# A change to a kernel

A Trainium2 kernel in raw Bass. Each change is traced through the code before it is run; then its result is given, and at the end why.

## The inputs

From the reference program:

~~~python
kernel_name = 'mk_flamingo_gated_d2_seqx_r4_b8fdc7'
~~~

The reference program's inputs, by name, type and shape:

~~~text
x: float32 [2, 512, 1024]
ctx_4096: float32 [2, 1024, 1024]
g_xattn: float32 [2]
g_ffn: float32 [2]
L0_xattn_x1_scale: float32 [1]
L0_xattn_x1_zp: float32 [1]
L0_xattn_x2_scale: float32 [1]
L0_xattn_x2_zp: float32 [1]
L0_ffn_W_int: int32 [1024, 1024]
L0_ffn_scale_i32: int32 [1024, 16]
L0_ffn_bias: float32 [1024]
L1_xattn_Wq: float32 [1024, 1024]
L1_xattn_Wk: float32 [1024, 256]
L1_xattn_Wv: float32 [1024, 256]
L1_xattn_Wo: float32 [1024, 1024]
L1_ffn_weight_packed: int32 [1024, 512]
L1_ffn_scales: float16 [1024, 32]
~~~

## The kernel

This version passes the check below. Parts that the changes do not touch are left out, as marked.

~~~python
import concourse.bass as bass
from concourse import mybir
from contextlib import ExitStack
ACT = mybir.ActivationFunctionType
ALU = mybir.AluOpType
AX = mybir.AxisListType
F32 = mybir.dt.float32
F16 = mybir.dt.float16
I32 = mybir.dt.int32
P = 128
EPS = 1e-5
MAGIC = 12582912.0
# ... lines 13 to 17 left out
def build(nc, x, ctxt, g_xattn, g_ffn, x1s, x1z, x2s, x2z, W_int, scale_i32, bias, Wq, Wk, Wv, Wo,
          packed, scales4, out):
# ... lines 20 to 22 left out
    T = B * S // P
    TB = S // P
    KD = D // P
    U = B * SK // P
    NCH = U // TB
# ... lines 28 to 51 left out
    with ExitStack() as ctx:
# ... lines 53 to 119 left out
        praw = regD[:, 8192:16384].bitcast(I32).rearrange("p (w j) -> p w j", w=KD)
        w2T = regK[:, :].rearrange("p (k n) -> p k n", k=KD)
        wk_hi, wk_lo, wv_hi, wv_lo = [regK[:, 2048 * i:2048 * (i + 1)].rearrange("p (k n) -> p k n", k=KD)
# ... lines 123 to 147 left out
        names = """pool_gate act_gate small_in wsc_in sc4_in bias_in wkv0 wkv1 wkv2 wkv3
            cin0 cin1 cin2 cin3 win0 win1 x_in0 x_in1 x_in2 praw_in
            ident_ok ones_ok small_mm sc_ok zp_ok gates_ok consts_ok bias_ok
            wkv_hi wkv_lo
            ctx_tr ct_hi ct_lo ctx_hi ctx_lo cth0 cth1 ctl0 ctl1 cq_pool cq_done
            wd_prod wd_tr wd_hi_ok wd_lo_ok
            kv_mm k_hi k_lo v_ev k_st v_st
            ln1_stat ln1_sd ln1_aff ln1_u ln1_q ln1_ready xt1_ev0 xt1_ev1 c1_ok x_c1 c2_mm c2_ev x_c2
            ab_mm ab_ev
# ... lines 157 to 192 left out
        def _(sp):
# ... lines 194 to 202 left out
            def ctx_turn(u):
                n = DMA_TURNED.index(u)
                cols = bass.ds((u // TB % 2) * 512 + (u % TB) * P, P)
                if u >= 2 * TB:
                    sp.wait_ge(s["kv_mm"], 6 * (u // TB - 1))
                sp.wait_ge(s["ctx_hi"], n + 1)
                sp.dma_start_transpose(ctxT_hi[:, :, cols], nat_hi[n % 2]).then_inc(cth[n % 2], 16)
                sp.wait_ge(s["ctx_lo"], n + 1)
                sp.dma_start_transpose(ctxT_lo[:, :, cols], nat_lo[n % 2]).then_inc(ctl[n % 2], 16)
            def store_k(c):
                b, half = c // 2, c % 2
                tok = bass.ds(half * 512, 512)
                sp.wait_ge(s["k_lo"], 2 * c + 2)
                sp.dma_start(KH[b, :, tok].rearrange("(m p) n -> p m n", p=P), kq_hi[:, :, :]).then_inc(s["k_st"], 16)
                sp.dma_start(KL[b, :, tok].rearrange("(m p) n -> p m n", p=P), kq_lo[:, :, :]).then_inc(s["k_st"], 16)
            def store_v(c):
                b, half = c // 2, c % 2
                sp.wait_ge(s["v_ev"], TB * c + TB)
                vt = bass.ds(half * P, P)
                sp.dma_start(VS[b, :, :, vt].rearrange("g p n -> p g n"),
                             vtmp[:, :].rearrange("p (g n) -> p g n", g=NKV)).then_inc(s["v_st"], 16)
            def load_w(view, k, slot):
                sp.dma_start(wraw[:, slot, :], view[:, k, :]).then_inc(win[slot], 16)
            def xt1(t):
                sp.wait_ge(s["ln1_ready"], t + 1)
                sp.dma_start_transpose(xT_hi[:, :, bass.ts(t, P)], u16[t % 2]).then_inc(xt1_ev[t % 2], 16)
            def xt2(t):
                sp.wait_ge(s["ln2_ready"], t + 1)
                sp.dma_start_transpose(xT_hi[:, :, bass.ts(t, P)], r16s[t % 2]).then_inc(xt2_ev[t % 2], 16)
            def xt3(t):
                sp.wait_ge(s["y3_hi"], t + 1)
                sp.dma_start_transpose(xT_hi[:, :, bass.ts(t, P)], y3_hi[t]).then_inc(xt3_hi[XT3[t]], 16)
                sp.wait_ge(s["y3_lo"], t + 1)
                sp.dma_start_transpose(xTl[:, :, bass.ts(t, P)], y3_lo[t]).then_inc(xt3_lo[XT3[t]], 16)
            load_ctx(0)
            load_wkv(2)
            load_wkv(3)
            for u in range(1, TB):
                load_ctx(u)
            load_wkv(0)
            load_wkv(1)
            load_ctx(4)
            sp.dma_start(wscale[:, :, :], scale_i32.rearrange("(w p) b -> p w b", p=P)).then_inc(s["wsc_in"], 16)
            load_wint(0)
            load_ctx(5)
            sp.dma_start(X[:, 0:2, :], x_v[:, 0:2, :]).then_inc(x_in[0], 16)
            load_ctx(6)
            load_wint(1)
            load_ctx(7)
            def after_wd(w):
                sp.wait_ge(s["wd_tr"], 2 * w + 2)
                if w < KD - 2:
                    load_wint(w + 2)
                else:
                    load_w(wq_v, w - (KD - 2), w % 2)
            for c in range(NCH - 1):
                u = TB * (c + 1)
# ... lines 260 to 267 stand in the diff
                    sp.dma_start(X[:, 2:4, :], x_v[:, 2:4, :]).then_inc(x_in[1], 16)
                ctx_turn(u + 2)
                after_wd(2 * c)
                if u + TB < U:
                    load_ctx(u + TB + 1)
                store_v(c)
                ctx_turn(u + 3)
                if u + TB < U:
                    load_ctx(u + TB + 2)
                xt1(2 * c)
                if c == 1:
                    sp.dma_start(X[:, 4:6, :], x_v[:, 4:6, :]).then_inc(x_in[1], 16)
# ... lines 280 to 291 stand in the diff
            xt1(T - 2)
            after_wd(7)
            xt1(T - 1)
            store_k(NCH - 1)
            sp.wait_ge(xt1_ev[1], 16 * (T // 2))
            sp.dma_start(biasB, bias.partition_broadcast(P)).then_inc(s["bias_in"], 16)
            def next_wq(k):
                sp.wait_ge(s["wq_ok"], k - 1)
                load_w(wq_v, k, k % 2)
            xt2(0)
            next_wq(2)
            xt2(1)
            next_wq(3)
            for t in range(2, 6):
                xt2(t)
# ... lines 307 to 317 stand in the diff
                sp.dma_start(QH[b, bass.ts(blk, P), :], kq_hi[:, par, :]).then_inc(q_st[par], 16)
                sp.dma_start(QL[b, bass.ts(blk, P), :], kq_lo[:, par, :]).then_inc(q_st[par], 16)
            def w2_turn(w):
                sp.wait_ge(s["w2_unp"], w + 1)
                sp.dma_start_transpose(w2T[:, :, bass.ts(w, P)], w2b[w % 2]).then_inc(w2_tr[w % 2], 16)
            def next_wo(k):
                if k < 2:
                    sp.wait_ge(s["wq_ok"], KD - 1 + k)
                else:
                    sp.wait_ge(s["wo_ok"], k - 1)
                load_w(wo_v, k, k % 2)
            def stage(g, par):
                b, kv = g // NKV, g % NKV
                for piece, src in enumerate((QH, QH, QL)):
                    sp.dma_start(qst[par][HD * piece:HD * piece + HD, :].rearrange("d (h q) -> d h q", h=REP),
                                 src[b, bass.ts(kv, P), :].rearrange("(h d) q -> d h q", d=HD)).then_inc(stg[par], 16)
                for piece, src in enumerate((KH, KL, KH)):
# ... lines 335 to 346 stand in the diff
            sp.wait_ge(s["v_st"], 16 * NCH)
            sp.wait_ge(q_st[0], 32)
            stage(0, 0)
            w2_turn(2)
            store_q(0, 4, 0)
            w2_turn(3)
            next_wo(2)
            store_q(0, 5, 1)
            sp.wait_ge(q_st[1], 32)
            stage(1, 1)
            w2_turn(4)
            next_wo(3)
            store_q(0, 6, 0)
            w2_turn(5)
            store_q(0, 7, 1)
            w2_turn(6)
            next_wo(4)
            store_q(1, 0, 0)
            w2_turn(7)
            next_wo(5)
            store_q(1, 1, 1)
            store_q(1, 2, 0)
            next_wo(6)
            store_q(1, 3, 1)
            next_wo(7)
            store_q(1, 4, 0)
            def put_max(g, par):
                sp.wait_ge(s["mt_cp"], g + 1)
                for r in range(2):
                    sp.dma_start(qst[par][96 + r:97 + r, :], mT[r][:, :]).then_inc(mrow[par], 16)
            put_max(0, 0)
            for n in range(5, KD):
                store_q(1, n, n % 2)
            for par in range(2):
                sp.wait_ge(q_st[par], 32 * KD)
            def step(g, cur, nxt, far, more=True):
                if more:
                    if isinstance(g, int) and g == 0:
                        sp.wait_ge(s["w2_unp"], KD)
                    else:
                        sp.wait_ge(s["pv_mm"], KT * g)
                    stage(g + 2, far)
                put_max(g + 1, nxt)
            step(0, 0, 1, 2)
            with sp.Fori(0, (G - 4) // 3) as i:
                step(3 * i + 1, 1, 2, 0)
                step(3 * i + 2, 2, 0, 1)
                step(3 * i + 3, 0, 1, 2)
            step(G - 3, 1, 2, 0)
            step(G - 2, 2, 0, 1, more=False)
            def xt4(t):
                sp.wait_ge(s["y_hi"], t + 1)
                sp.dma_start_transpose(xT_hi[:, :, bass.ts(t, P)], y_hi).then_inc(s["xt4_hi"], 16)
                sp.wait_ge(s["y_lo"], t + 1)
# ... lines 401 to 410 left out
        def _(pool):
# ... lines 412 to 475 left out
            pool.wait_ge(s["ab_mm"], 4 * T)
# ... lines 477 to 516 left out
            def fold(g, half):
                pool.wait_ge(s["p_add"], NPAIR * g + 2 * half + 2)
                pool.sem_inc(s["pool_gate"], 1)
# ... lines 520 to 551 left out
        def _(act):
# ... lines 553 to 564 left out
                act.wait_ge(cin[u % TB], 16 * (u // TB + 1))
                if n >= 2:
                    act.wait_ge(cth[n % 2], 16 * (n // 2))
                    act.wait_ge(s["ctx_lo"], n - 1)
                nc.scalar.activation(nat_hi[n % 2], cx[:, u % TB, :], ACT.Copy).then_inc(s["ctx_hi"], 1)
            def turned_high(u, b0):
                n = PE_TURNED.index(u)
                cols = bass.ds((u // TB % 2) * 512 + (u % TB) * P, P)
                for h in range(2):
                    act.wait_ge(s["ctx_tr"], 2 * n + h + 1)
                    nc.scalar.activation(ctxT_hi[:, 4 * h:4 * h + 4, cols], bank4(b0 + h),
                                         ACT.Copy).then_inc(s["ct_hi"], 1)
            def wd_high(w):
                if w == 0:
                    act.wait_ge(s["wkv_lo"], 4)
                for h in range(2):
                    act.wait_ge(s["wd_tr"], 2 * w + h + 1)
                    nc.scalar.activation(wd_hi[:, 4 * h:4 * h + 4, bass.ts(w, P)], bank4(6 + h),
                                         ACT.Copy).then_inc(s["wd_hi_ok"], 1)
            def ln_sd(first, n, stat, at, ok):
                act.wait_ge(stat, at)
                nc.scalar.activation(sd[:, first:first + n], mv[:, first:first + n, 1], ACT.Sqrt,
                                     bias=EPSC).then_inc(ok, 1)
            def ln1_affine(t):
                act.wait_ge(s["ln1_aff"], t // 2 + 1)
                if t > 0:
                    act.drain()
                nc.scalar.activation(y[:, :], X[:, t, :], ACT.Relu, bias=bb[:, t:t + 1],
                                     scale=rr[:, t:t + 1]).then_inc(s["ln1_u"], 1)
            def ln1_out(t):
                act.wait_ge(s["ln1_q"], t + 1)
                if t >= 2:
                    act.wait_ge(xt1_ev[t % 2], 16 * (t // 2))
                nc.scalar.activation(u16[t % 2], y[:, :], ACT.Identity, bias=NMZ,
                                     accum_out=c1[:, t:t + 1]).then_inc(s["ln1_ready"], 1)
            def k_out(c, m, first):
                if not first:
                    act.wait_ge(s["k_st"], 32 * c)
                act.wait_ge(s["kv_mm"], 6 * c + m + 5)
                nc.scalar.activation(kq_hi[:, m, :], bank[4 + m], ACT.Copy, scale=1.0 / WS).then_inc(s["k_hi"], 1)
            def v_out(c, j, first):
                if not first:
                    act.wait_ge(s["v_st"], 16 * c)
                act.wait_ge(s["kv_mm"], 6 * c + j + 1)
                nc.scalar.activation(
                    vtmp[:, :].rearrange("p (g j d) -> p g j d", g=NKV, j=TB)[:, :, j, :],
                    bank[j][:, 0:KV].rearrange("p (g d) -> p g d", g=NKV), ACT.Copy,
                    scale=1.0 / WS).then_inc(s["v_ev"], 1)
            turned_high(0, 0)
            wkv_high(2)
            wkv_high(3)
            turned_high(1, 2)
            turned_high(2, 4)
            act.wait_ge(s["sc_ok"], 1)
            nc.scalar.activation(sc[:, 8:12], sc[:, 0:4], ACT.Tanh).then_inc(s["gates_ok"], 1)
# ... lines 620 to 627 stand in the diff
            def ln1_root(c):
                ln_sd(2 * c, 2, s["ln1_stat"], c + 1, s["ln1_sd"])
            def chunk(c, first=False):
                u = TB * (c + 1)
                turned_high(u, 6)
# ... lines 633 to 642 stand in the diff
                ln1_out(2 * c)
                k_out(c, 0, first)
                ln1_affine(2 * c + 1)
                wd_high(2 * c + 1)
                ln1_out(2 * c + 1)
                k_out(c, 1, first)
            for c in range(NCH - 1):
                chunk(c, first=(c == 0))
            c = NCH - 1
            v_out(c, 0, False)
            v_out(c, 1, False)
            wd_high(T - 2)
            v_out(c, 2, False)
            v_out(c, 3, False)
            ln1_root(c)
            k_out(c, 0, False)
            ln1_affine(T - 2)
            ln1_out(T - 2)
            ln1_affine(T - 1)
            for n in range(2 * B):
                c2_out(n)
            wd_high(T - 1)
            ln1_out(T - 1)
            k_out(c, 1, False)
            def ln2_deviation(t):
                act.wait_ge(s["ln2_stat"], t + 1)
                nc.scalar.activation(dev[t % 2], X[:, t, :], ACT.Identity, bias=mv[:, t, 0:1],
                                     scale=-1.0).then_inc(s["ln2_dev"], 1)
            def ln2_round(t):
                act.wait_ge(s["ln2_inv"], t + 1)
                nc.scalar.activation(dev[t % 2], dev[t % 2], ACT.Identity, bias=MAG, scale=ninv[:, t:t + 1])
                if t == 0:
                    act.wait_ge(xt1_ev[0], 16 * (T // 2))
                elif t == 1:
                    act.wait_ge(s["k_st"], 32 * NCH)
                else:
                    act.wait_ge(xt2_ev[t % 2], 16 * (t // 2))
                act.drain()
                nc.scalar.activation(r16s[t % 2], dev[t % 2], ACT.Identity, bias=NMAG).then_inc(s["ln2_q"], 1)
            def y3_out(t):
                act.wait_ge(s["ln3_aff"], t // 2 + 1)
                if t == 0:
                    act.wait_ge(s["v_st"], 16 * NCH)
                elif t >= 2:
                    act.wait_ge(s["y3_lo"], t - 1)
                nc.scalar.activation(ys[t % 2], X[:, t, :], ACT.Identity, bias=bb[:, t:t + 1], scale=rr[:, t:t + 1])
                act.drain()
                nc.scalar.activation(y3_hi[t], ys[t % 2], ACT.Copy).then_inc(s["y3_hi"], 1)
            def ln3_root(p):
                ln_sd(2 * p, 2, s["ln3_stat"], 2 * p + 2, s["ln3_sd"])
            def wq_high(k):
                act.wait_ge(win[k % 2], 16 * (N_WD // 2 + k // 2 + 1))
                nc.scalar.activation(wq_hi[:, k, :], wraw[:, k % 2, :], ACT.Copy, scale=WS).then_inc(s["wq_hi_ok"], 1)
            def wo_high(k):
                act.wait_ge(win[k % 2], 16 * ((N_WD + N_WQ) // 2 + k // 2 + 1))
                if k == 0:
                    act.wait_ge(xt3_hi[0], 16 * TB)
                    act.wait_ge(xt3_lo[0], 16 * TB)
                nc.scalar.activation(wo_hi[:, k, :], wraw[:, k % 2, :], ACT.Copy, scale=WS).then_inc(s["wo_hi_ok"], 1)
            ln2_deviation(0)
            wq_high(0)
            for t in range(T):
                ln2_round(t)
                if t == 5:
                    ln3_root(0)
                if t < T - 1:
                    ln2_deviation(t + 1)
                if t == 2:
                    ln_sd(0, TB, s["ln2_stat"], TB, s["ln2_sd"])
                if t < 5:
                    wq_high(t + 1)
                if t == 5:
                    y3_out(0)
                    y3_out(1)
                    wq_high(6)
                if t == 6:
                    ln_sd(TB, TB, s["ln2_stat"], T, s["ln2_sd"])
            ln3_root(1)
            y3_out(2)
            y3_out(3)
            wq_high(7)
# ... lines 724 to 729 stand in the diff
                if not first:
                    act.wait_ge(q_st[par], 32 * (KD // 2 * b + blk // 2))
                nc.scalar.activation(kq_hi[:, par, :], bank[4 + par], ACT.Copy, scale=1.0 / WS).then_inc(s["q_hi"], 1)
            y3_out(6)
            q_high(0, 0, 0, True)
            y3_out(7)
            q_high(0, 1, 1, True)
            for n in range(2, 2 * KD):
                q_high(n // KD, n % KD, n % 2)
                if n in WO_AFTER:
                    wo_high(WO_AFTER.index(n))
            def exps(g, kt, h, first):
                act.wait_ge(s["st_mm"], 32 * g + 4 * kt + h + 1)
                if h == 0 and not (first and kt < 4):
                    act.wait_ge(s["pv_mm"], KT * g + kt - 3)
                    act.wait_ge(s["p_add"], NPAIR * g + kt // 2 - 1)
                nc.scalar.activation(probs[:, kt % 4, h, :], bank[4 + h % 2], ACT.Exp,
                                     scale=SCALE).then_inc(s["exp_ok"], 1)
            def o_high(g):
                act.wait_ge(s["o_ready"], g + 1)
                nc.scalar.activation(xT_hi[:, g % NKV, bass.ds((g // NKV) * S, S)], o_sb,
                                     ACT.Copy).then_inc(s["o_hi"], 1)
            def acc_out(g):
                act.wait_ge(s["pv_mm"], KT * (g + 1))
                if not (isinstance(g, int) and g == 0):
                    act.wait_ge(s["o_ready"], g)
                else:
                    act.wait_ge(s["w2_unp"], KD)
                nc.scalar.activation(acc_sb, bank[6], ACT.Copy).then_inc(s["acc_ev"], 1)
            def att(g, n=2):
                for kt in range(KT):
                    for h in range(REP):
                        exps(g, kt, h, n == 0)
                        if kt == 0 and h == 1 and n >= 1:
                            acc_out(g - 1)
                    if kt == 4 and n >= 2:
                        o_high(g - 2)
            att(0, 0)
            att(1, 1)
            with act.Fori(2, G) as g:
                att(g)
            o_high(G - 2)
            acc_out(G - 1)
            o_high(G - 1)
            def y_high(t, first=False):
                act.wait_ge(s["ln4_ready"], t + 1)
                if first:
                    act.wait_ge(s["o_lo"], G)
                else:
                    act.wait_ge(s["xt4_hi"], 16 * t)
                nc.scalar.activation(y_hi, y[:, :], ACT.Copy).then_inc(s["y_hi"], 1)
                if first:
                    act.wait_ge(s["c1_ok"], 1)
                nc.scalar.activation(X[:, t, :], X[:, t, :], ACT.Identity,
                                     bias=c1[:, bass.ds(t, 1)]).then_inc(s["x_c1"], 1)
# ... lines 785 to 788 left out
        def _(dve):
# ... lines 790 to 806 left out
            def consts():
                dve.wait_ge(s["gates_ok"], 1)
                v.tensor_tensor(AL, TX0, S1, ALU.mult)
                v.tensor_scalar(NZ1, Z1, -1.0, ZC, ALU.mult, ALU.add)
                v.tensor_scalar(NZ2, Z2, -1.0, ZC, ALU.mult, ALU.add)
                v.tensor_scalar(BE, TF0, 1.0 / WS, None, ALU.mult)
                v.tensor_scalar(GA, TX1, 1.0 / WS, None, ALU.mult)
                v.tensor_scalar(NBE, TF0, -0.5 / WS, None, ALU.mult)
                d()
                v.tensor_tensor(AL, AL, S2, ALU.mult)
                v.tensor_tensor(KZZ, NZ1, NZ2, ALU.mult)
                d()
                v.tensor_tensor(NZ1A, NZ1, AL, ALU.mult)
                v.tensor_tensor(NZ2A, NZ2, AL, ALU.mult)
                v.tensor_tensor(KZZ, KZZ, AL, ALU.mult)
                d()
                v.tensor_scalar(KZZ, KZZ, float(D), None, ALU.mult).then_inc(s["consts_ok"], 1)
            def wkv_low(n):
                hi, lo = (wk_hi, wv_hi)[n // 2], (wk_lo, wv_lo)[n // 2]
                part = slice(4 * (n % 2), 4 * (n % 2) + 4)
                dve.wait_ge(s["wkv_hi"], (n + 2) % 4 + 1)
                v.scalar_tensor_tensor(out=lo[:, part, :], in0=wkv_raw[:, n, :].rearrange("p (k n) -> p k n", k=4),
                                       scalar=WS, in1=hi[:, part, :], op0=ALU.mult,
                                       op1=ALU.subtract).then_inc(s["wkv_lo"], 1)
# ... lines 831 to 838 left out
            def turned_low(u, b0):
                n = PE_TURNED.index(u)
                cols = bass.ds((u // TB % 2) * 512 + (u % TB) * P, P)
                for h in range(2):
                    dve.wait_ge(s["ct_hi"], 2 * n + h + 1)
                    v.tensor_tensor(ctxT_lo[:, 4 * h:4 * h + 4, cols], bank4(b0 + h),
                                    ctxT_hi[:, 4 * h:4 * h + 4, cols], ALU.subtract).then_inc(s["ct_lo"], 1)
# ... lines 846 to 851 left out
            def ctx_round(u):
                dve.wait_ge(s["cq_pool"], u + 1)
                v.tensor_scalar(r2[:, u, :], cx[:, u % TB, :], MAGIC, MAGIC + ZC, ALU.add,
                                ALU.subtract).then_inc(s["cq_done"], 1)
# ... lines 856 to 869 left out
                v.tensor_scalar(nhalf[:, c], mv[:, c, 1], EPS, -0.5, ALU.add, ALU.mult)
                dve.wait_ge(ok, at)
                v.reciprocal(rr[:, c], sd[:, c])
                d()
                v.tensor_tensor(ra[:, c], rr[:, c], rr[:, c], ALU.mult)
                d()
                v.tensor_tensor(ra[:, c], ra[:, c], nhalf[:, c], ALU.mult)
                d()
                v.scalar_tensor_tensor(out=rr[:, c], in0=ra[:, c], scalar=1.5, in1=rr[:, c], op0=ALU.add, op1=ALU.mult)
                d()
            def root(n=1):
                r, ve, nh, a = (rs[:, 2 * i:2 * i + n] for i in range(4))
                d()
                v.tensor_scalar(ve, mv[:, 0:n, 1], EPS, None, ALU.add)
                d()
                v.tensor_scalar(a.bitcast(I32), ve.bitcast(I32), 1, None, ALU.logical_shift_right)
                v.tensor_scalar(nh, ve, -0.5, None, ALU.mult)
                d()
                v.tensor_scalar(r.bitcast(I32), a.bitcast(I32), -1.0, float(RSQRT_SEED), ALU.mult, ALU.add)
                for _ in range(3):
                    d()
                    if n == 1:
                        v.scalar_tensor_tensor(out=a, in0=r, scalar=nh, in1=r, op0=ALU.mult, op1=ALU.mult)
                    else:
                        v.tensor_tensor(a, r, r, ALU.mult)
                        d()
                        v.tensor_tensor(a, a, nh, ALU.mult)
                    d()
                    v.scalar_tensor_tensor(out=r, in0=a, scalar=1.5, in1=r, op0=ALU.add, op1=ALU.mult)
                d()
            def normalize(t, i=0, dst=y[:, :]):
                return v.tensor_scalar(dst, X[:, t, :], mv[:, i, 0:1], rs[:, i:i + 1], ALU.subtract, ALU.mult)
            def ln1_affine(c):
                p = slice(2 * c, 2 * c + 2)
                root_of(2 * c, 2, s["ln1_sd"], c + 1)
                v.tensor_scalar(rr[:, p], rr[:, p], IS1, None, ALU.mult)
                d()
                v.scalar_tensor_tensor(out=bb[:, p], in0=mv[:, p, 0], scalar=-1.0, in1=rr[:, p], op0=ALU.mult,
                                       op1=ALU.mult)
                d()
                v.tensor_scalar(bb[:, p], bb[:, p], Z1, None, ALU.add).then_inc(s["ln1_aff"], 1)
            def ln1_round(t):
                dve.wait_ge(s["ln1_u"], t + 1)
                v.tensor_scalar(y[:, :], y[:, :], 255.0, MAGIC, ALU.min, ALU.add).then_inc(s["ln1_q"], 1)
            def k_low(c, m):
                dve.wait_ge(s["k_hi"], 2 * c + m + 1)
                v.scalar_tensor_tensor(out=kq_lo[:, m, :], in0=bank[4 + m], scalar=1.0 / WS, in1=kq_hi[:, m, :],
                                       op0=ALU.mult, op1=ALU.subtract).then_inc(s["k_lo"], 1)
            zero_points()
            turned_low(0, 0)
            wkv_low(2)
            wkv_low(3)
            turned_low(1, 2)
            ctx_round(0)
# ... lines 924 to 943 stand in the diff
                wd_scale(2 * c + 1)
                if c == 0:
                    dve.wait_ge(x_in[0], 16)
                else:
                    dve.wait_ge(x_in[1], 16 * c)
                ln1_stats(c)
                ln1_affine(c)
                ctx_low(u + 2)
                ctx_round(u + 1)
                ln1_round(2 * c)
                ctx_low(u + 3)
                ctx_round(u + 2)
                k_low(c, 0)
                ln1_round(2 * c + 1)
                wd_low(2 * c + 1)
# ... lines 959 to 964 stand in the diff
            c = NCH - 1
            wd_low(T - 2)
            wd_scale(T - 1)
            dve.wait_ge(s["x_in2"], 16)
            ln1_stats(c)
            ln1_affine(c)
            k_low(c, 0)
            ln1_round(T - 2)
            ln1_round(T - 1)
            wd_low(T - 1)
            k_low(c, 1)
            def bias_scale():
                dve.wait_ge(s["bias_in"], 16)
                v.tensor_scalar(biasB, biasB, TF0, None, ALU.mult).then_inc(s["bias_ok"], 1)
                d()
            def ab_out(i):
                kind, t = AB_OPS[i]
                if kind == "a":
                    dve.wait_ge(s["x_c2"], t + 1)
                else:
                    dve.wait_ge(s["bias_add"], t + 1)
                for h in range(2):
                    dve.wait_ge(s["ab_mm"], 2 * i + h + 1)
                    half = X[:, t, h * H2:(h + 1) * H2]
                    v.scalar_tensor_tensor(out=half, in0=bank[AB[i % 3][h]], scalar=AL if kind == "a" else sB[:, t:t + 1],
                                           in1=half, op0=ALU.mult, op1=ALU.add).then_inc(s["ab_ev"], 1)
                d()
            def a_out(t):
                ab_out(AB_OPS.index(("a", t)))
            def a_stats(t):
                stats(t, t).then_inc(s["ln2_stat"], 1)
            def b_out(t):
                ab_out(AB_OPS.index(("b", t)))
                stats(t, t).then_inc(s["ln3_stat"], 1)
            def ln2_reduce(t):
                dve.wait_ge(s["ln2_dev"], t + 1)
                v.tensor_reduce(am_p[:, t:t + 1], dev[t % 2], AX.X, ALU.max, apply_absolute_value=True)
                d()
                v.tensor_scalar(step_p[:, t:t + 1], am_p[:, t:t + 1], 1e-8 * EPS ** 0.5, 1.0 / 127.0, ALU.max, ALU.mult)
                d()
                v.tensor_scalar(ra_p[:, t:t + 1], step_p[:, t:t + 1], -1.0, None, ALU.mult)
                d()
                v.reciprocal(ninv[:, t:t + 1], ra_p[:, t:t + 1]).then_inc(s["ln2_inv"], 1)
            def newton(c, ok, at):
                dve.wait_ge(ok, at)
                v.reciprocal(rr[:, c], sd[:, c])
                d()
                v.tensor_tensor(ra_p[:, c], rr[:, c], rr[:, c], ALU.mult)
                d()
                v.scalar_tensor_tensor(out=ra[:, c], in0=mv[:, c, 1], scalar=EPS, in1=ra_p[:, c], op0=ALU.add,
                                       op1=ALU.mult)
                d()
            def ln2_clip(t):
                dve.wait_ge(s["ln2_q"], t + 1)
# ... lines 1019 to 1085 left out
            def unpack(w, first=False):
                v.tensor_scalar(nib[:, 0, :], praw[:, w, :], 15, None, ALU.bitwise_and)
                v.tensor_scalar(nib[:, 1, :], praw[:, w, :], 4, 15, ALU.logical_shift_right, ALU.bitwise_and)
# ... lines 1089 to 1119 left out
            dve.wait_ge(s["praw_in"], 16)
# ... lines 1121 to 1179 left out
                                           op1=ALU.add).then_inc(s["f_ev"], 1)
            o_out(0)
            o_out(1)
            for n in range(2):
                invert(G - 1, n)
            dve.wait_ge(s["o_ready"], G)
            ln4(0, True)
            with dve.Fori(0, T - 2) as t:
                o_out(t + 2)
                ln4(t + 1)
            f_out(0)
            ln4(T - 1)
            for t in range(2):
                f_out(1 + t)
            with dve.Fori(3, T) as t:
                f_out(t)
        @block.tensor
        def _(pe):
            pe.wait_ge(s["ident_ok"], 1)
            def turn32(src, b0, done):
                for h in range(2):
                    for k in range(4):
                        m = pe.transpose(bank[b0 + h][:, k * P:(k + 1) * P], src[:, (4 * h + k) * P:(4 * h + k + 1) * P],
                                         id32[:, :])
                    m.then_inc(done, 1)
            def ctx_turn(u, b0):
                pe.wait_ge(cin[u % TB], 16 * (u // TB + 1))
                if u == TB - 1:
                    pe.wait_ge(s["sc_ok"], 1)
                elif u == TB:
                    pe.wait_ge(s["ct_lo"], 2 * TB)
                elif u > TB:
                    pe.wait_ge(s["wd_lo_ok"], 4 * (u // TB - 1))
                turn32(cx[:, u % TB, :], b0, s["ctx_tr"])
            def wd_turn(w):
                pe.wait_ge(s["wd_prod"], w + 1)
                if w > 0:
                    pe.wait_ge(s["wd_lo_ok"], 2 * w)
                if w % 2 == 0 and w < KD - 2:
                    pe.wait_ge(s["ct_lo"], 2 * (TB + 1 + w // 2))
                turn32(wraw[:, w % 2, :], 6, s["wd_tr"])
            def three(dst, whi, wlo, xhi, xlo, between=lambda j: None):
                for k in range(KD):
                    if k in (2, 4, 6):
                        between(k // 2)
                    pe.matmul(dst, whi(k), xhi(k), start=(k == 0), stop=False)
                    pe.matmul(dst, whi(k), xlo(k), start=False, stop=False)
                    m = pe.matmul(dst, wlo(k), xhi(k), start=False, stop=(k == KD - 1))
                return m
            def v_proj(c, j):
                u = TB * c + j
                if u in PE_TURNED:
                    pe.wait_ge(s["ct_lo"], 2 * PE_TURNED.index(u) + 2)
                else:
                    n = DMA_TURNED.index(u)
# ... lines 1235 to 1249 stand in the diff
                elif m == 0:
                    pe.wait_ge(s["wkv_lo"], 4)
                t0 = (c % 2) * 512
                three(bank[4 + m], lambda k: wk_hi[:, k, m * P:(m + 1) * P], lambda k: wk_lo[:, k, m * P:(m + 1) * P],
                      lambda k: ctxT_hi[:, k, bass.ds(t0, 512)],
                      lambda k: ctxT_lo[:, k, bass.ds(t0, 512)]).then_inc(s["kv_mm"], 1)
            def c2_sum(n):
                if n == 0:
                    pe.wait_ge(s["cq_done"], U)
                pe.wait_ge(s["v_ev"], U - TB + n + 1)
                for k in range(KD):
                    m = pe.matmul(bank[n], ones16[:, :],
# ... lines 1262 to 1271 stand in the diff
            v_proj(0, 1)
            ctx_turn(3, 6)
# ... lines 1274 to 1290 stand in the diff
                        c2_sum(n)
                wd_turn(2 * c + 1)
                k_proj(c, 1)
            def stage_ab(i):
                kind, t = AB_OPS[i]
                if i in (0, 2):
                    pe.wait_ge(s["c2_ev"], i + 2)
                elif i == 1:
                    pe.wait_ge(s["k_lo"], 2 * NCH)
                if kind == "b" and t == 0:
                    pe.wait_ge(s["wd_lo_ok"], 2 * KD)
                if kind == "a":
                    pe.wait_ge(xt1_ev[t % 2], 16 * (t // 2 + 1))
                else:
                    pe.wait_ge(xt2_ev[t % 2], 16 * (t // 2 + 1))
                for h in range(2):
                    cols = slice(h * H2, (h + 1) * H2)
                    if i >= 3:
                        pe.wait_ge(s["ab_ev"], 2 * i + h - 5)
                    for k in range(KD):
                        x_k = xT_hi[:, k, t * P:(t + 1) * P]
                        if kind == "a":
                            m = pe.matmul(bank[AB[i % 3][h]], x_k, r2[:, (t // TB) * KD + k, cols], start=(k == 0),
                                          stop=(k == KD - 1))
                        else:
                            pe.matmul(bank[AB[i % 3][h]], x_k, wd_hi[:, k, cols], start=(k == 0), stop=False)
                            m = pe.matmul(bank[AB[i % 3][h]], x_k, wd_lo[:, k, cols], start=False, stop=(k == KD - 1))
                    m.then_inc(s["ab_mm"], 1)
            for i in range(2 * T):
                stage_ab(i)
            def max_scores(g, par, n, slot=None):
                slot = n % 2 if slot is None else slot
                if not isinstance(n, int) or n >= 2 or not isinstance(g, int) or g > 0:
                    pe.wait_ge(s["mx_red"], ITEMS * g + n - 1)
                for half in range(2):
                    max_half(par, n, slot, half)
            def max_half(par, n, slot, half):
                m = pe.matmul(mpair[slot][:, half, :], qst[par][0:96, bass.ds(n * P, P)],
                              kst[par][0:96, half * 512:(half + 1) * 512], start=True, stop=True)
                if half == 1:
                    m.then_inc(s["mx_mm"], 1)
            def q_proj(b, blk, par, first=False, between=lambda j: None):
                if first:
                    pe.wait_ge(s["ab_ev"], 4 * T - 4)
                else:
                    pe.wait_ge(s["q_lo"], KD * b + blk - 1)
                three(bank[4 + par], lambda k: wq_hi[:, k, bass.ts(blk, P)], lambda k: wq_lo[:, k, bass.ts(blk, P)],
                      lambda k: xT_hi[:, k, b * S:(b + 1) * S],
                      lambda k: xTl[:, k, b * S:(b + 1) * S], between).then_inc(s["q_mm"], 1)
            pe.wait_ge(s["wq_ok"], KD)
            pe.wait_ge(xt3_hi[0], 16 * TB)
            pe.wait_ge(xt3_lo[0], 16 * TB)
            for blk in range(KD):
                q_proj(0, blk, blk % 2, blk < 2)
# ... lines 1345 to 1351 left out
            def q1_step(n):
                items = Q1_ITEMS[n]
                def between(j):
                    if j == 1 and len(items) == 3:
                        max_scores(*items[1][:1], *items[1])
                    if j == 3 and len(items) > 1:
                        if items[-1] == (1, 1):
                            pe.wait_ge(s["mt_cp"], 1)
                        max_scores(*items[-1][:1], *items[-1])
                    if j == 3 and n == 5:
                        turn_max(0, 0)
# ... lines 1363 to 1365 left out
                q_proj(1, n, n % 2, between=between)
# ... lines 1367 to 1494 left out
~~~

## The check

Each version is built for the chip and then run in the instruction-level simulator with its race detector on. The run must end, and the outputs must be finite and agree with the reference within bounds. A version can fail by a data race, a semaphore race, a deadlock, NaN or inf, wrong values, a read of memory that it has not written, or a refusal by the build. The simulator fills memory that was never written with NaN and refuses most reads of bytes that still belong to an earlier tile.

## Change 1, to the kernel above

~~~diff
--- before.py
+++ after.py
@@ -260,8 +260,6 @@
                 ctx_turn(u + 1)
                 if c > 0:
                     store_k(c - 1)
-                if c > 0:
-                    after_wd(2 * c - 1)
                 if u + TB < U:
                     load_ctx(u + TB)
                 if c == 0:
@@ -280,12 +278,12 @@
                     sp.dma_start(scale4[:, :, :], scales4.rearrange("(w p) b -> p w b", p=P)).then_inc(s["sc4_in"], 16)
                 if u + TB < U:
                     load_ctx(u + TB + 3)
+                after_wd(2 * c + 1)
                 xt1(2 * c + 1)
             for i in range(2):
                 sp.wait_ge(cth[i], 16 * len(DMA_TURNED[i::2]))
                 sp.wait_ge(ctl[i], 16 * len(DMA_TURNED[i::2]))
             sp.dma_start(X[:, 6:8, :], x_v[:, 6:8, :]).then_inc(s["x_in2"], 16)
-            after_wd(5)
             store_k(NCH - 2)
             after_wd(6)
             store_v(NCH - 1)
@@ -307,11 +305,7 @@
                 next_wq(t + 2)
             xt2(6)
             xt2(7)
-            for t in range(6):
-                xt3(t)
-            sp.wait_ge(s["ab_mm"], 4 * T)
-            sp.dma_start(praw[:, :, :], packed.rearrange("(w p) j -> p w j", p=P)).then_inc(s["praw_in"], 16)
-            for t in range(6, T):
+            for t in range(T):
                 xt3(t)
             def store_q(b, blk, par):
                 sp.wait_ge(s["q_lo"], KD * b + blk + 1)
@@ -335,12 +329,12 @@
                     sp.dma_start(kst[par][HD * piece:HD * piece + HD, :],
                                  src[b, bass.ts(kv, HD), :]).then_inc(stg[par], 16)
                 sp.dma_start(vst[par], VS[b, kv, :, :]).then_inc(stg[par], 16)
-            next_wo(0)
-            next_wo(1)
             store_q(0, 0, 0)
             store_q(0, 1, 1)
+            next_wo(0)
             w2_turn(0)
             store_q(0, 2, 0)
+            next_wo(1)
             w2_turn(1)
             store_q(0, 3, 1)
             sp.wait_ge(s["k_st"], 32 * NCH)
@@ -620,8 +614,9 @@
             turned_high(3, 6)
             wkv_high(0)
             wkv_high(1)
-            act.wait_ge(s["consts_ok"], 1)
             def c2_out(n):
+                if n == 0:
+                    act.wait_ge(s["consts_ok"], 1)
                 act.wait_ge(s["c2_mm"], n + 1)
                 nc.scalar.activation(c2[:, n // 2, (n % 2) * H2:(n % 2 + 1) * H2], bank[n], ACT.Copy,
                                      scale=NZ1A).then_inc(s["c2_ev"], 1)
@@ -633,10 +628,10 @@
                 ctx_high(u + 1)
                 v_out(c, 0, first)
                 v_out(c, 1, first)
+                v_out(c, 2, first)
                 wd_high(2 * c)
                 ctx_high(u + 2)
                 ln1_root(c)
-                v_out(c, 2, first)
                 ln1_affine(2 * c)
                 v_out(c, 3, first)
                 ctx_high(u + 3)
@@ -724,6 +719,9 @@
             ln3_root(2)
             y3_out(4)
             y3_out(5)
+            act.wait_ge(s["ab_mm"], 4 * T)
+            act.sem_inc(s["act_gate"], 1)
+            act.dma_start(praw[:, :, :], packed.rearrange("(w p) j -> p w j", p=P)).then_inc(s["praw_in"], 16)
             ln3_root(3)
             def q_high(b, blk, par, first=False):
                 act.wait_ge(s["q_mm"], KD * b + blk + 1)
@@ -924,20 +922,21 @@
             turned_low(2, 4)
             ctx_round(1)
             turned_low(3, 6)
-            consts()
             wkv_low(0)
             ctx_round(2)
             wkv_low(1)
-            ctx_round(3)
+            turned_low(4, 6)
             dve.wait_ge(s["wsc_in"], 16)
             wd_scale(0)
+            ctx_round(3)
             def ln1_stats(c):
                 stats(2 * c, 2 * c)
                 stats(2 * c + 1, 2 * c + 1).then_inc(s["ln1_stat"], 1)
                 d()
             def chunk(c):
                 u = TB * (c + 1)
-                turned_low(u, 6)
+                if c > 0:
+                    turned_low(u, 6)
                 ctx_low(u + 1)
                 ctx_round(u)
                 wd_low(2 * c)
@@ -959,6 +958,8 @@
                 wd_scale(2 * c + 2)
                 ctx_round(u + 3)
                 k_low(c, 1)
+                if c == 0:
+                    consts()
                 d()
             for c in range(NCH - 1):
                 chunk(c)
@@ -1235,15 +1236,18 @@
                     pe.wait_ge(cth[n % 2], 16 * (n // 2 + 1))
                     pe.wait_ge(ctl[n % 2], 16 * (n // 2 + 1))
                 if u == 0:
-                    pe.wait_ge(s["wkv_lo"], 2)
+                    pe.wait_ge(s["wkv_lo"], 1)
                 if c > 0:
                     pe.wait_ge(s["v_ev"], TB * (c - 1) + j + 1)
                 elif j >= 2:
                     pe.wait_ge(s["ct_lo"], 2 * j)
+                def between(i):
+                    if u == 0 and i == 2:
+                        pe.wait_ge(s["wkv_lo"], 2)
                 t0 = (c % 2) * 512
                 three(bank[j][:, 0:KV], lambda k: ctxT_hi[:, k, bass.ds(t0 + j * P, P)],
                       lambda k: ctxT_lo[:, k, bass.ds(t0 + j * P, P)], lambda k: wv_hi[:, k, :],
-                      lambda k: wv_lo[:, k, :]).then_inc(s["kv_mm"], 1)
+                      lambda k: wv_lo[:, k, :], between).then_inc(s["kv_mm"], 1)
             def k_proj(c, m):
                 if c > 0:
                     pe.wait_ge(s["k_lo"], 2 * (c - 1) + m + 1)
@@ -1262,10 +1266,10 @@
                                   r2[:, KD * (n // 2) + k, (n % 2) * H2:(n % 2 + 1) * H2], start=(k == 0),
                                   stop=(k == KD - 1))
                 m.then_inc(s["c2_mm"], 1)
+            ctx_turn(0, 0)
             pe.wait_ge(s["ones_ok"], 1)
             pe.wait_ge(s["small_in"], 96)
             pe.matmul(bank[6][:, 0:8], ones_row, small_row, start=True, stop=True).then_inc(s["small_mm"], 1)
-            ctx_turn(0, 0)
             ctx_turn(1, 2)
             v_proj(0, 0)
             ctx_turn(2, 4)
@@ -1274,17 +1278,22 @@
             v_proj(0, 2)
             ctx_turn(4, 6)
             v_proj(0, 3)
-            for c in range(NCH):
+            k_proj(0, 0)
+            wd_turn(0)
+            k_proj(0, 1)
+            wd_turn(1)
+            for c in range(1, NCH):
                 last = c == NCH - 1
-                if 0 < c < NCH - 1:
+                v_proj(c, 0)
+                if not last:
                     ctx_turn(TB * (c + 1), 6)
-                if c > 0:
-                    v_proj(c, 0)
-                    v_proj(c, 1)
-                wd_turn(2 * c)
-                if c > 0:
-                    v_proj(c, 2)
-                    v_proj(c, 3)
+                v_proj(c, 1)
+                if last:
+                    wd_turn(2 * c)
+                v_proj(c, 2)
+                if not last:
+                    wd_turn(2 * c)
+                v_proj(c, 3)
                 k_proj(c, 0)
                 if last:
                     for n in range(2 * B):
~~~

### Trace

1. The diff, hunk by hunk.
- SP chunk loop: `after_wd(2c-1)` goes from the head of chunk c, and `after_wd(2c+1)` is added before `xt1(2c+1)`. The late `after_wd(5)` goes. Touches `wraw`, `win`, `wd_tr`.
- SP: the `ab_mm` wait and the `praw` load leave, and xt3 runs 0..7 in one loop.
- SP: `next_wo(0)` and `next_wo(1)` move behind some `store_q` and `w2_turn`.
- ACT: the `consts_ok` wait moves into `c2_out(0)`. `v_out(c,2)` moves before `wd_high(2c)`. The `praw` load enters after `y3_out(5)`, with an `act_gate` increment.
- DVE: `consts()` moves to the end of chunk 0, `turned_low(4,6)` into the prologue, `ctx_round(3)` behind `wd_scale(0)`.
- PE: `wkv_lo` is waited at 1, then at 2 inside `v_proj(0,0)`. `ctx_turn(0,0)` precedes the small matmul. Chunk loop reordered.

2. Sizes. Column ranges of 512 and T=8 give TB=4, KD=8, U=16, NCH=4. PE-turned chunks are 0,1,2,3,4,8,12; the other nine go by DMA.

3. SP `after_wd`, c=0. `sp.wait_ge(s["wd_tr"], 2 * w + 2)` with w=1 needs 4. PE `wd_turn(1)` needs `wd_prod`>=2 and `wd_lo_ok`>=2. `wd_scale(1)` reads slot 1 from the prologue's `load_wint(1)`, and `wd_low(0)` precedes it on DVE. Nothing there waits for `xt1(1)`. Chunk 1: `wd_scale(3)` needs `load_wint(3)`, now issued at the end of chunk 0. Chunk 2: `after_wd(5)` issues `load_wint(7)`, so w=0..7 are each served once: 0..5 in the loop, 6 and 7 in the tail. A slot is reloaded only after both transposes of its old contents.

4. Does the new SP order close a cycle? `load_ctx(11)` in chunk 0 presumably needs `ctx_round(7)`, which follows `wd_scale(2)`; that needs `load_wint(2)` from `after_wd(0)`, earlier on SP. `store_k(0)` in chunk 1 needs `k_low(0,1)`, which needs no later SP work. `ln1_out(2)` waits for `xt1(0)`, already issued. No cycle shows.

5. PE and ACT, chunk 0. PE now runs `k_proj(0,0)`, `wd_turn(0)`, `k_proj(0,1)`, `wd_turn(1)`. ACT wants v_out 0,1,2, `wd_high(0)`, v_out 3, `k_out(0,0)`, `wd_high(1)`, `k_out(0,1)`. PE's first-chunk projections wait for no eviction of an earlier projection, so PE runs ahead. `kv_mm` still counts v0..v3,k0,k1 as 1..6, matching `6 * c + j + 1` and `6 * c + m + 5`.

6. Chunk 1: `v_proj(1,0)` needs `ct_lo`>=10 and `v_ev`>=1. `ctx_turn(8,6)` needs `wd_lo_ok`>=4, the end of `wd_low(1)` in DVE chunk 0. ACT's `turned_high(8,6)` then runs, DVE's `turned_low` brings `ct_lo` to 12, and `wd_turn(2)` asks for 2*(4+1+1)=12. `v_out(1,2)` precedes `wd_high(2)`, and PE puts `v_proj(1,2)` before `wd_turn(2)`. Its DMA-turned chunk 6 was issued in SP chunk 0. In the last chunk PE keeps v1, `wd_turn(6)`, v2, as ACT's unchanged tail wants.

7. Banks 6 and 7: could two tenants overlap? ctx_turn(4) waits `ct_lo`>=8; `wd_turn(0)` waits 10; `wd_turn(1)` waits `wd_lo_ok`>=2; `ctx_turn(8)` waits 4; `wd_turn(2)` waits 12; `wd_turn(4)` waits 14. Each follows the DVE read that ends the previous tenancy. The small matmul in bank 6 is followed by `ctx_turn(3,6)` under `sc_ok`. `ctx_turn(0,0)` has banks 0 and 1, unused before. Bank 0 is then reused by `v_proj(0,0)` under `ct_lo`>=2.

8. ctxT halves. `turned_high(8)` overwrites columns 0..127, which PE read in v/k_proj(0). Those precede `ctx_turn(8,6)` on PE, and the Trainium skill's TensorE page has matmuls complete in program order. For 12 the readers are v/k_proj(1), also earlier.

9. `v_proj(0,0)`: the first DVE increment of `wkv_lo` is `wkv_low(2)`, k parts 0..3 of wv. `between(2)` runs at k=4, where `pe.wait_ge(s["wkv_lo"], 2)` covers parts 4..7 from `wkv_low(3)`. The hi halves are covered because each `wkv_low` waits on `wkv_hi`. The group's start flag stays on k=0.

10. DVE prologue: can `turned_low(4,6)` hang? It needs `turned_high(4,6)`, PE `ctx_turn(4,6)`, `load_ctx(4)` and `ct_lo`>=8, all available after `turned_low(3,6)`. SP's `load_ctx(7)` presumably waits on `ctx_round(3)`; that needs `wsc_in` and `load_wint(0)`, both issued earlier on SP. ACT reaches `turned_high(4,6)` because the `consts_ok` wait no longer stands before it; left there it would have blocked.

11. `consts()` late: who reads its results? Printed: `c2_out` with `NZ1A`, behind `consts_ok`; `ab_out` with `AL`, later on DVE. `ln1_affine` uses `IS1` and `Z1`, not written in `consts`. `EPSC` and `NMZ` are not written there either, and ACT's uses follow DVE semaphores. Any Pool readers and the body of `wd_scale` are left out. Inside `consts` its own `d()` calls separate dependent steps, and a `d()` follows it.

12. `praw` on ACT. `ab_mm` gets two increments per op over 16 ops, so 32=4*T. Could ACT stall PE? `stage_ab(15)` needs `ab_ev`>=26 and 27, DVE work on op 12, and `xt2(7)`, whose `ln2_round(7)` is already past on ACT. Nothing later on ACT is needed: `ln3_root(3)` itself needs all eight stats.

13. Is the destination free? `praw` covers `regD[:, 8192:16384]`; its other tenants are not printed. The old load waited for `ab_mm` 32 plus the waits of xt3(0..5), but not for those transposes' completion. The new one keeps `ab_mm` and drops y3_lo>=6 and y3_hi>=6. The layout that would make that matter is left out. DMA from ACT is legal, and a plain copy beside SP transposes needs no serialization.

14. The removed SP wait: xt3(6) and xt3(7) overwrite xT columns read by b ops. They wait `y3_hi`>=7 and 8, and ACT reaches those only after its own `ab_mm` wait. `store_q` follows `q_lo`, later still.

15. `act_gate` gains one increment. No other use of it is printed; `fold` shows the same wait-then-increment pattern on Pool.

16. `next_wo(0)` follows `store_q(0,1)`; `wo_high(0)` comes at n>=2 on ACT, after both of the q_high calls it needs. `next_wo(1)` sits behind `w2_turn(0)` and `store_q(0,2)`. Could `wo_high(1)` block the unpack that `w2_turn(0)` needs? Only if DVE unpacked tile 0 after wo work for k=1; that order is left out. Slot reuse still follows `wq_ok` 7 and 8.

17. Forecast: no fault is met on the printed lines. The riskiest new access is the `praw` write from ACT, closed by `act.wait_ge(s["ab_mm"], 4 * T)`. The remaining risk lies in hidden Pool waits on `consts_ok` or `act_gate`, and the DVE order around unpack. A pass is expected.

Verdict before the run: it passes the check (chance of passing: 82 in 100).

### Result

The version passed the check. It also gave the right result on a Trainium2 chip.

## Why change 1 passed

A near version deadlocked:

~~~text
DeadlockException: Deadlock detected!
simulate(): machine quiescent with 8 timeline(s) still parked — deadlock:
  Core 0: DVE waits for ACT, ACT waits for DVE.
  The program has branches, so an instruction said to be still to come may never run.
  Core 0: DVE is stuck at I-1804 (TensorTensor, kernel.py:843): ct_hi (Sem131) is 8 and must be >= 9. ACT I-972 (Activation, kernel.py:569) would add 1, but comes 1 instruction after I-971, where ACT is stuck; 5 more instructions would add to it.
[cut]
~~~

From that version to this one:

~~~diff
--- before.py
+++ after.py
@@ -615,5 +615,4 @@
             wkv_high(0)
             wkv_high(1)
-            act.wait_ge(s["consts_ok"], 1)
             def c2_out(n):
                 if n == 0:
~~~

The easiest place to break is the early `turned_low(4, 6)` on DVE together with the late `consts()`. `turned_low` for u=4 waits on `ct_hi` at 2*4+0+1 = 9, which only ACT's `turned_high(u, 6)` in `chunk(0)` supplies. `consts()`, the source of `consts_ok`, now comes at the end of DVE's chunk 0, behind that wait.

In this version ACT meets `act.wait_ge(s["consts_ok"], 1)` only inside `c2_out`, under `if n == 0:`, in the last chunk. So `turned_high(4, 6)` runs, `ct_hi` passes 9, and DVE goes on to `consts()`.

The near version kept the same wait in ACT's prologue too. Its message fits: `ct_hi` is 8 (four turned chunks, two each) and must be 9. ACT stands at I-971, one before the activation that would add; that activation and the 5 more are the two increments for each of chunks 4, 8 and 12. I-971 is likely the `consts_ok` wait, as it is the line removed.

The rule comes from the code and the message: each queue issues in order, so a wait must not stand before an increment that its own producer needs first. In the kernel before the change, `consts()` ran in DVE's prologue before any wait for chunk 4, which made the early ACT wait harmless.

The trace in hindsight. The forecast was right. Step 10 decided it: the `consts_ok` wait no longer stands before `turned_high(4,6)`, and "left there it would have blocked", which is what the near version did. One number is false. Step 12 says "`stage_ab(15)` needs `ab_ev`>=26 and 27"; the code's 2*15 + h - 5 gives 25 and 26, which are the two increments of op 12, so its conclusion stands. Steps 4, 11, 13, 15 and 16 rested partly on left-out lines. The pass settles, for this run, the doubts about hidden waiters on `consts_ok` and `act_gate`, the place of `praw` in `regD`, and the DVE order around unpack.

To carry over. When a producer moves later on one engine, compare every wait on its semaphore with what the producer's queue now needs first; a wait that sits ahead of that work on the other engine closes a cycle.
